# A change to a kernel

A Trainium2 kernel in raw Bass. Each change is traced through the code before it is run; then its result is given, and at the end why.

## The inputs

From the reference program:

~~~python
kernel_name = 'mk_cond_seq_d2_seqx_r8_b1f871'
~~~

The reference program's inputs, by name, type and shape:

~~~text
x: float32 [2, 512, 128]
cond_1024: float32 [2, 128]
L0_cond_norm1_w: float32 [128]
L0_cond_film1_w: float32 [128, 256]
L0_cond_film1_b: float32 [256]
L0_cond_q_w: float32 [128, 128]
L0_cond_q_b: float32 [128]
L0_cond_k_w: float32 [128, 128]
L0_cond_k_b: float32 [128]
L0_cond_v_w: float32 [128, 128]
L0_cond_v_b: float32 [128]
L0_cond_proj_w: float32 [128, 128]
L0_cond_proj_b: float32 [128]
L0_cond_norm2_w: float32 [128]
L0_cond_film2_w: float32 [128, 256]
L0_cond_film2_b: float32 [256]
L0_cond_mlp_w1: float32 [128, 512]
L0_cond_mlp_b1: float32 [512]
L0_cond_mlp_w2: float32 [512, 128]
L0_cond_mlp_b2: float32 [128]
L1_cond_W_ada: float32 [128, 128]
L1_cond_b_ada: float32 [128]
L1_cond_ln1_g: float32 [128]
L1_cond_ln1_b: float32 [128]
L1_cond_Wqkv: float32 [3072, 128]
L1_cond_qn_g: float32 [64]
L1_cond_qn_b: float32 [64]
L1_cond_kn_g: float32 [64]
L1_cond_kn_b: float32 [64]
L1_cond_Wout: float32 [128, 1024]
L1_cond_mlp_g: float32 [128]
L1_cond_mlp_b: float32 [128]
L1_cond_Wgate: float32 [8, 128]
L1_cond_fc1s: float32 [8, 512, 128]
L1_cond_b1s: float32 [8, 512]
L1_cond_fc2s: float32 [8, 128, 512]
L1_cond_b2s: float32 [8, 128]
~~~

## The kernel

This version passes the check below. Parts that the changes do not touch are left out, as marked.

~~~python
from contextlib import ExitStack
import concourse.bass as bass
from concourse import mybir
P = 128
F32 = mybir.dt.float32
F32R = mybir.dt.float32r
BF16 = mybir.dt.bfloat16
I32 = mybir.dt.int32
ALU = mybir.AluOpType
ACT = mybir.ActivationFunctionType
AX = mybir.AxisListType.X
BYTES = {F32: 4, F32R: 4, BF16: 2, I32: 4}
# ... lines 13 to 25 left out
def film_attention_then_expert_choice(
# ... lines 27 to 30 left out
    B, N, D = x.shape
    TOK = B * N
    TC = TOK // P
    NC = N // P
    HD = qn_g.shape[0]
    H = Wqkv.shape[0] // 3 // HD
    WC = Wqkv.shape[0] // P
    KC = H * HD // P
    HID = mlp_w1.shape[1]
    HC = HID // P
    E, DD, _ = fc1s.shape
# ... lines 42 to 45 left out
    PAIRS = 3
    RUN = 2 * PAIRS * B
    assert UNITS % RUN == 2 * PER
    EPS0, EPS1 = 1e-6, 1e-5
# ... lines 50 to 56 left out
    with ctx:
# ... lines 58 to 67 left out
        def sem(name):
            return ctx.enter_context(nc.semaphore(name))
        pair0 = ctx.enter_context(nc.psum_tensor("pair0", [P, 2, 512], F32))
        bank = [pair0[:, 0, :], pair0[:, 1, :]]
# ... lines 72 to 77 left out
        ident = keep("ident", [P, P])
# ... lines 79 to 94 left out
        wgate_T = keep("wgate_T", [P, E])
# ... lines 96 to 108 left out
        xn = early("xn", [P, TC, D])
# ... lines 110 to 115 left out
        x_mid = early("x_mid", [P, TC, D])
# ... lines 117 to 130 left out
        wgate = early("wgate", [E, D])
# ... lines 132 to 135 left out
        wqkv_raw = early("wqkv_raw", [P, WC, D])
# ... lines 137 to 153 left out
        v_s = loop("v_s", [P, 2 * PAIRS, NC, D + 1])
        kq32 = loop("kq32", [P, 2, N // 2])
        q_s = loop("q_s", [P, PAIRS, 2, N], F32R)
        k_s = loop("k_s", [P, PAIRS, 2, N], F32R)
        k_low = loop("k_low", [P, PAIRS, 2, N], F32R)
        q_shift = loop("q_shift", [P, PAIRS, 2, N], F32R)
# ... lines 160 to 197 left out
        w_rows = Area(area_start + 20 * E * D)("w_rows", [E, 2, N])
        w_slot = moe("w_slot", [P, E])
        early_in, late_in, film1_in, film2_in, wada_in, x_loaded, qkv_in, bcast_in, mlp_in, wqkv_in, wout_in, fc_in = (
            sem(n) for n in ("early_in", "late_in", "film1_in", "film2_in", "wada_in", "x_loaded", "qkv_in", "bcast_in", "mlp_in",
                             "wqkv_in", "wout_in", "fc_in"))
        proj_in = sem("proj_in")
        consts = sem("consts")
        act_step, dve_step, pool_step = sem("act_step"), sem("dve_step"), sem("pool_step")
        cols_T, cols_ready, cond_exp, silu_ready, film1_done, ada_done, affine_ready = (
            sem(n) for n in ("cols_T", "cols_ready", "cond_exp", "silu_ready", "film1_done",
                             "ada_done", "affine_ready"))
        norm_in, norm_sq, norm_ss, norm_rstd, norm_done, norm_T, h_act, h_dve, h_split = (
            sem(n) for n in ("norm_in", "norm_sq", "norm_ss", "norm_rstd", "norm_done", "norm_T",
                             "h_act", "h_dve", "h_split"))
        xpb_ready, xmb_ready = sem("xpb_ready"), sem("xmb_ready")
        qkv0_done, q0_ready, k0_ready, v0_ready = (
            sem(n) for n in ("qkv0_done", "q0_ready", "k0_ready", "v0_ready"))
        s0_done, max0_done, exp0_done, p0_ready, pT0_done, pT0_copied, o0_done, o0_copied, proj0_done, mid_ready = (
            sem(n) for n in ("s0_done", "max0_done", "exp0_done", "p0_ready", "pT0_done", "pT0_copied",
                             "o0_done", "o0_copied", "proj0_done", "mid_ready"))
        u0_done, gelu0_done, y0_done = sem("u0_done"), sem("gelu0_done"), sem("y0_done")
        wT_done, wT_copied, w_split = (sem(n) for n in ("wT_done", "wT_copied", "w_split"))
        centring_ready, centre_ready = sem("centring_ready"), sem("centre_ready")
        qkv_done, sq_done, qk_taken, mean_ready, rstd_done, normed, v_placed = (
            sem(n) for n in ("qkv_done", "sq_done", "qk_taken", "mean_ready", "rstd_done", "normed", "v_placed"))
        kqT_done, kq_affine, highs_done, lows_done, q_hi_moved, split_done, o_normed = (
            sem(n) for n in ("kqT_done", "kq_affine", "highs_done", "lows_done", "q_hi_moved", "split_done",
                             "o_normed"))
        o_rec_done = sem("o_rec_done")
        sq_summed = sem("sq_summed")
# ... lines 228 to 234 stand in the diff
        tn_means, tn_ss, tn_scale, tn_done, tn_high, tn_diff, tn_split = (
            sem(n) for n in ("tn_means", "tn_ss", "tn_scale", "tn_done", "tn_high", "tn_diff", "tn_split"))
        digit_step, cmp_done, count_done = sem("digit_step"), sem("cmp_done"), sem("count_done")
        masks_ready, ranks_done, taken_ready, slots_done, slots_ready, hots_done, gate_split = (
            sem(n) for n in ("masks_ready", "ranks_done", "taken_ready", "slots_done", "slots_ready",
                             "hots_done", "gate_split"))
        fcT_done, fcT_copied = sem("fcT_done"), sem("fcT_copied")
        xg_done, xg_ready, wslot_done, wslot_ready, hotT_done, hotT_copied = (
            sem(n) for n in ("xg_done", "xg_ready", "wslot_done", "wslot_ready", "hotT_done",
                             "hotT_copied"))
        w_rows_done, w_rows_copied = sem("w_rows_done"), sem("w_rows_copied")
        sum_copied, sumT_done = sem("sum_copied"), sem("sumT_done")
        fc1_done, gelu_done, fc2_done, y_ready, sum_done, final_ready, stored = (
            sem(n) for n in ("fc1_done", "gelu_done", "fc2_done", "y_ready", "sum_done", "final_ready",
                             "stored"))
        def banks_of(p):
            return {1: pair0, 3: pair4}.get(p, pair) if isinstance(p, int) else pair
        def in_banks(p):
            return banks_of(p)[:, :, :].rearrange("p a (c w) -> p (a c) w", c=2)
        def piece_at(t, p_in, lo=0, hi=P):
            half = p_in % 2 * (N // 2)
            return t[lo:hi, p_in // 2 % PAIRS, :, half:half + N // 2]
        def kq_from(p):
            return kq_second[:, :, :] if isinstance(p, int) and p in (1, 3) else kq32[:, :, :]
        def turn_bank(p):
            return bank[3] if isinstance(p, int) and p < 2 else bank[1]
        def pair_free(p, p_in):
            return 4 * (p - 4) if p_in % 2 == 0 else 4 * (p - 5)
        def due(u, lo, hi):
            return not isinstance(u, int) or lo <= u <= hi
# ... lines 265 to 274 left out
        QK_BANKS, WOUT_BANKS, V_BANKS = 2 * KC // 4, KC // 4, H // 4
        W_BANKS = QK_BANKS + WOUT_BANKS + V_BANKS
        SPLITS = QK_BANKS + V_BANKS
        def weight_bank(n):
            return bank[7] if n < QK_BANKS + WOUT_BANKS else bank[5 + n % 2]
        def weight_part(t, n):
            if n < QK_BANKS:
                kind, h0 = (1, 0)[n * 4 // KC], n * 8 % H
                return t[:, h0:h0 + 8, kind * HD:kind * HD + HD]
            m = n - QK_BANKS - WOUT_BANKS
            h0 = m // 2 * 8
            return t[:, h0:h0 + 8, 2 * HD:2 * HD + D].rearrange("p (k t) d -> p t k d", t=2)[:, m % 2, :, :]
        def weight_psum(n):
            return weight_bank(n)[:, :].rearrange("p (h d) -> p h d", d=HD if n < QK_BANKS else D)
# ... lines 289 to 306 left out
        def _(sp):
            for dst, src in early_loads:
                sp.dma_start(dst, src).then_inc(early_in, 16)
            sp.dma_start(film1[:, :], film1_w).then_inc(film1_in, 16)
            for t, src in ((wq0, q_w), (wk0, k_w), (wv0, v_w)):
                sp.dma_start(t[:, :], src).then_inc(qkv_in, 16)
# ... lines 313 to 318 stand in the diff
            sp.dma_start(film2[:, :], film2_w).then_inc(film2_in, 16)
            sp.dma_start(wp0[:, :], proj_w).then_inc(proj_in, 16)
            sp.dma_start(w10[:, :], mlp_w1).then_inc(mlp_in, 16)
# ... lines 322 to 327 stand in the diff
            sp.dma_start(fc1_raw[:, :, :, :], fc1s.rearrange("e (c p) d -> p e c d", p=P)).then_inc(fc_in, 16)
            sp.dma_start(fc2_raw[:, :, :], fc2s.rearrange("e d h -> d e h")).then_inc(fc_in, 16)
            sp.dma_start(b2_all[:, :, :], b2s.unsqueeze(0).to_broadcast([P, E, D])).then_inc(fc_in, 16)
            for half in range(2):
                sp.wait_ge(final_ready, half + 1)
                sp.dma_start(out[half].rearrange("(c p) d -> p c d", p=P),
                             final[:, half * NC:half * NC + NC, :]).then_inc(stored, 16)
            sp.wait_ge(stored, 32)
        @block.gpsimd
        def _(pool):
            steps = [0]
            def link(ins):
                steps[0] += 1
                ins.then_inc(pool_step, 1)
                pool.wait_ge(pool_step, steps[0])
            link(pool.memset(ident[:, :], 0.0))
            pool.affine_select(out=ident[:, :], in_=ident[:, :], compare_op=ALU.not_equal, fill=1.0, base=0,
                               pattern=[[-1, P]], channel_multiplier=1).then_inc(consts, 1)
            pool.memset(minus_half[:, :], -0.5).then_inc(consts, 1)
            link(pool.memset(head_eps[:, :], HD * EPS1))
            link(pool.memset(ones_bf[:, :], 1.0))
# ... lines 349 to 353 left out
            link(pool.memset(centring[:, :], 0.0))
            link(pool.memset(centring[0:HD, 0:HD], -1.0 / HD))
            link(pool.memset(centring[HD:P, HD:P], -1.0 / HD))
            pool.tensor_tensor(centring[:, :], centring[:, :], ident[:, :], ALU.add).then_inc(centring_ready, 1)
            pool.wait_ge(centring_ready, 1)
            link(pool.tensor_scalar(minus_ident[:, :], ident[:, :], -1.0, None, ALU.mult))
            link(pool.memset(own_chunk[:, :, :], 0.0))
            link(pool.affine_select(out=own_chunk[:, :, :], in_=own_chunk[:, :, :], compare_op=ALU.not_equal, fill=1.0,
                                    base=0, pattern=[[-1, NC], [0, P]], channel_multiplier=1))
            def norm_scale(k, b, eps):
                pool.wait_ge(norm_ss, 2 * k + b + 1)
                at = slice(b * NC, b * NC + NC)
                link(pool.tensor_scalar(meansq[:, at], sumsq[:, at], 1.0 / D, eps, ALU.mult, ALU.add))
                pool.tensor_tensor(rstd[:, at], meansq[:, at], minus_half[:, at], ALU.pow).then_inc(norm_rstd, 1)
            norm_scale(0, 0, EPS0)
            norm_scale(0, 1, EPS0)
            pool.wait_ge(x_loaded, 16)
            pool.wait_ge(bcast_in, 48)
            pool.wait_ge(norm_done, 2)
# ... lines 373 to 385 stand in the diff
                                   mb0[:, :].unsqueeze(1).to_broadcast([P, NC, D]), ALU.add).then_inc(xmb_ready, 1)
            norm_scale(2, 0, EPS1)
            def piece_scale(p, p_in, lows_before):
                wait(pool, sq_summed, p + 1)
                wait(pool, lows_done, 2 * lows_before)
                wait(pool, rstd_done, p)
# ... lines 392 to 396 left out
                pool.tensor_tensor(qk_rstd[:, p_in % 2, :, :].rearrange("p c t -> p (c t)"),
                                   qk_ms[:, :, :].rearrange("p c t -> p (c t)"),
                                   minus_half[:, 0:2 * NC], ALU.pow).then_inc(rstd_done, 1)
            def piece_low(p, p_in, scales_before):
                wait(pool, highs_done, p + 1)
                wait(pool, rstd_done, scales_before)
                wait(pool, st_done, pair_free(p, p_in))
                for lo, dst in ((HD, q_s), (0, k_low)):
                    hi = lo + HD
                    pool.tensor_tensor(piece_at(dst, p_in, lo, hi), kq32[lo:hi, :, :],
                                       piece_at(k_s, p_in, lo, hi).bitcast(F32), ALU.subtract)\
                        .then_inc(lows_done, 1)
            def piece_norm(p, p_in):
                wait(pool, rstd_done, p + 1)
# ... lines 411 to 416 left out
            def time(u, r, head):
                if due(u, 0, UNITS - 3):
                    piece_norm(u + 2, r + 2)
                if due(u, 0, UNITS - 3):
# ... lines 421 to 441 stand in the diff
            link(pool.tensor_tensor(rstd[:, :], meansq[:, :], minus_half[:, :], ALU.pow))
            pool.tensor_tensor(shift[:, :], centre[:, :], rstd[:, :], ALU.mult).then_inc(tn_scale, 1)
# ... lines 444 to 450 stand in the diff
                   .then_inc(norm_sq, 1)
            square(x_in, 0)
            square(x_in, 1)
            act.wait_ge(cols_ready, 1)
            act.activation(silu[:, 0, :], cols[:, 0:B], ACT.Exp, scale=-1.0).then_inc(cond_exp, 1)
            def into_h(k):
# ... lines 457 to 459 left out
                act.activation(h_T[:, 0:N], bank[1][:, :], ACT.Identity, bias=affine[:, k, 1, 0:1],
                               scale=affine[:, k, 0, 0:1]).then_inc(h_act, 1)
            into_h(0)
            for b in range(B):
                act.wait_ge(qkv0_done, 3 * b + 2)
                act.activation(kT0[:, b * N:b * N + N], bank[5 + b][:, :], ACT.Identity, bias=col("k_b"))\
                   .then_inc(k0_ready, 1)
            def turned0(g):
                act.wait_ge(pT0_done, g + 1)
                wait(act, o0_done, g - 1)
                act.activation(pT0[:, g % 2, :, :].rearrange("p c n -> p (c n)"), bank[3 + g % 2][:, :],
                               ACT.Copy).then_inc(pT0_copied, 1)
            def copy_weights(n):
                act.wait_ge(wT_done, n + 1)
                if n < QK_BANKS or n >= QK_BANKS + WOUT_BANKS:
                    act.activation(weight_part(w_hi, n), weight_psum(n), ACT.Copy).then_inc(wT_copied, 1)
                else:
                    m = n - QK_BANKS
                    act.activation(wout_T[:, 4 * m:4 * m + 4, :].rearrange("p c d -> p (c d)"),
                                   weight_bank(n)[:, :], ACT.Copy).then_inc(wT_copied, 1)
            for g in range(TC):
# ... lines 481 to 486 left out
                if 1 <= g <= QK_BANKS + WOUT_BANKS:
                    copy_weights(g - 1)
            turned0(TC - 2)
            act.wait_ge(mid_ready, 1)
            square(x_mid, 0)
            turned0(TC - 1)
            act.wait_ge(exp0_done, TC)
            act.activation(table_call[:, 0:1], minus_half[:, 0:1], ACT.Gelu)
            copy_weights(QK_BANKS + WOUT_BANKS)
# ... lines 496 to 502 stand in the diff
                act.activation(u0[:, c, b * N:b * N + N], bank[3 + n % 2][:, :], ACT.Gelu,
# ... lines 504 to 517 stand in the diff
                               bank[1][:, half * (N // 2):(half + 1) * (N // 2)], ACT.Identity,
                               bias=affine[:, 2, 1, 0:1], scale=affine[:, 2, 0, 0:1]).then_inc(h_act, 1)
            act.activation(table_call[:, 0:1], minus_half[:, 0:1], ACT.Exp)
            def piece_square(p):
# ... lines 522 to 525 left out
            def piece_copy(p, p_in):
                wait(act, normed, p - 1)
                act.activation(qk_raw[:, p_in % 2, :, :], in_banks(p)[:, :, 0:2 * HD], ACT.Copy)\
                   .then_inc(qk_taken, 1)
            def piece_v(p, p_in):
                wait(act, pv_done, pair_free(p, p_in))
                heads, chunks = p_in // 2 % PAIRS * 2, p_in % 2 * 2
                act.activation(v_s[:, heads:heads + 2, chunks:chunks + 2, 0:D],
                               in_banks(p)[:, :, 2 * HD:2 * HD + D].rearrange("p (c h) d -> p h c d", h=2), ACT.Copy)\
                   .then_inc(v_placed, 1)
            def piece_affine(p):
# ... lines 537 to 542 stand in the diff
                wait(act, highs_done, p + 1)
                act.activation(piece_at(q_s, p_in, 0, HD), piece_at(k_s, p_in, HD, P).bitcast(F32), ACT.Copy)\
                   .then_inc(q_hi_moved, 1)
            def q_high_beside(p, p_in):
                wait(act, q_hi_moved, p + 1)
                wait(act, st_done, pair_free(p, p_in))
# ... lines 549 to 556 stand in the diff
                act.activation(piece_at(k_s, p_in, HD, P), piece_at(k_s, p_in, 0, HD).bitcast(F32), ACT.Copy)\
                   .then_inc(split_done, 1)
            def keys_exp(u, k):
                wait(act, st_done, 4 * u + k + 1)
                wait(act, pv_done, 4 * u + k - 1)
                act.activation(probs_T[:, k % 2, :], bank[2 + k % 2][:, :], ACT.Exp).then_inc(exp_done, 1)
            def time(u, r, head):
# ... lines 564 to 567 left out
                if isinstance(u, int) and u == 2:
# ... lines 569 to 579 left out
                    q_high(u + 2, r + 2)
                if back:
                    keys_exp(u - 1, 3)
                if turning:
# ... lines 584 to 599 stand in the diff
            act.wait_ge(norm_T, 6)
            for half in range(2):
                at = half * (N // 2)
                act.activation(h_T[:, N + at:N + at + N // 2], bank[2][:, at:at + N // 2], ACT.Identity,
# ... lines 604 to 624 left out
            for b in range(B):
# ... lines 626 to 629 left out
                if b == 0:
                    act.wait_ge(xaT_done, 1)
                    act.activation(xa_T[:, 0:N], bank[6], ACT.Copy).then_inc(xaT_act, 1)
# ... lines 633 to 639 left out
            def copy_experts(n):
                act.wait_ge(fcT_done, n + 1)
                dst = fc1_T[:, n, :] if n < E else fc2_T[:, n - E, :, :].rearrange("p c d -> p (c d)")
                act.activation(dst, bank[1 + n % 4][:, :], ACT.Copy).then_inc(fcT_copied, 1)
# ... lines 644 to 649 left out
            for half in range(2):
                at = slice(half * NC, half * NC + NC)
                act.wait_ge(tn_done, NC * (half + 1))
                act.activation(tn_hi[:, at, :], tn[:, at, :], ACT.Copy).then_inc(tn_high, 1)
# ... lines 654 to 683 left out
            act.activation(sum_T[:, 0:N], bank[7], ACT.Copy).then_inc(sum_copied, 1)
        @block.vector
        def _(dve):
            steps = [0]
            def link(ins):
                steps[0] += 1
                ins.then_inc(dve_step, 1)
                dve.wait_ge(dve_step, steps[0])
# ... lines 692 to 695 left out
            def scaled(k, b, src):
                dve.wait_ge(norm_rstd, 2 * k + b + 1)
                at = slice(b * NC, b * NC + NC)
                dve.tensor_tensor(xn[:, at, :], src[:, at, :], spread(rstd[:, at], [P, NC, D]), ALU.mult)\
                   .then_inc(norm_done, 1)
            def into_h(k):
                dve.wait_ge(norm_T, 2 * k + 2)
                dve.tensor_scalar(h_T[:, N:TOK], bank[2][:, :], affine[:, k, 0, 1:2], affine[:, k, 1, 1:2],
# ... lines 704 to 709 left out
            link(dve.tensor_scalar(silu[:, 0, :], silu[:, 0, :], 1.0, None, ALU.add))
            link(dve.reciprocal(silu[:, 1, :], silu[:, 0, :]))
            dve.tensor_tensor(silu[:, 2, :], silu[:, 1, :], cols[:, 0:B], ALU.mult).then_inc(silu_ready, 1)
            scaled(0, 0, x_in)
            def film_affine(k, film, fb, w):
                link(dve.tensor_scalar(affine[:, k, 0, :], film[:, 0:B], col(fb), 1.0, ALU.add, ALU.add))
                dve.tensor_scalar(affine[:, k, 0, :], affine[:, k, 0, :], col(w), None, ALU.mult)
                link(dve.tensor_scalar(affine[:, k, 1, :], film[:, B:2 * B], col(fb, 1), None, ALU.add))
# ... lines 718 to 720 left out
            scaled(0, 1, x_in)
            def late_cols():
                dve.wait_ge(cols_T, 2)
                link(dve.tensor_copy(cols[:, EARLY:NROWS], bank[0][:, 0:NROWS - EARLY]))
# ... lines 725 to 728 left out
            def late_affine():
# ... lines 730 to 733 left out
                link(dve.tensor_scalar(affine[:, 2, 1, :], bank[0][:, 8:8 + B], col("b_ada"), col("ln1_b"),
# ... lines 735 to 738 left out
            for b in range(B):
                dve.wait_ge(qkv0_done, 3 * b + 1)
                dve.tensor_scalar(qT0[:, b * N:b * N + N], bank[3 + b][:, :], col("q_b"), float(D) ** -0.5,
                                  ALU.add, ALU.mult).then_inc(q0_ready, 1)
                dve.wait_ge(qkv0_done, 3 * b + 3)
                dve.tensor_tensor(v0[:, b * NC:b * NC + NC, :],
                                  bank[(7, 0)[b]][:, :].rearrange("p (c d) -> p c d", d=D),
                                  vb0[:, :].unsqueeze(1).to_broadcast([P, NC, D]), ALU.add).then_inc(v0_ready, 1)
            def attended0(b):
                dve.wait_ge(o0_done, NC * (b + 1))
                dve.tensor_copy(oT0[:, b * N:b * N + N], bank[5 + b][:, :]).then_inc(o0_copied, 1)
            def batch_out0(b):
                dve.wait_ge(proj0_done, b + 1)
                dve.wait_ge(xpb_ready, 1)
                dve.tensor_tensor(x_mid[:, b * NC:b * NC + NC, :], x_in[:, b * NC:b * NC + NC, :],
                                  bank[(7, 0)[b]][:, :].rearrange("p (c d) -> p c d", d=D), ALU.add)\
                   .then_inc(mid_ready, 1)
            def weights_low(n):
                dve.wait_ge(wT_copied, n + 1)
                dve.tensor_tensor(weight_part(w_lo, n), weight_psum(n), weight_part(w_hi, n).bitcast(F32),
                                  ALU.subtract).then_inc(w_split, 1)
            for g in range(TC + 1):
                if g < TC:
# ... lines 762 to 775 stand in the diff
                    late_affine()
                if g == NC + 2:
                    attended0(0)
# ... lines 779 to 794 stand in the diff
                dve.wait_ge(xmb_ready, b + 1)
                link(dve.tensor_tensor(x_att[:, at, :], x_mid[:, at, :],
                                       bank[(7, 4)[b]][:, :].rearrange("p (c d) -> p c d", d=D), ALU.add))
                link(dve.tensor_reduce(centre[:, at], x_att[:, at, :], AX, ALU.add, negate=True))
            def split_h(lo, hi):
                at = slice(lo, hi)
                link(dve.tensor_copy(h_hi[:, at], h_T[:, at]))
                dve.tensor_tensor(h_lo[:, at], h_T[:, at], h_hi[:, at].bitcast(F32), ALU.subtract)\
                   .then_inc(h_split, 1)
            at = slice(0, NC)
            block_out(0)
# ... lines 806 to 812 stand in the diff
                split_h(half * (N // 2), (half + 1) * (N // 2))
            def piece_ss(p):
                wait(dve, sq_done, p + 1)
                wait(dve, mean_ready, p)
                dve.tensor_reduce(qk_ss[:, :, :], qk_sq[:, :, :, :], AX, ALU.add).then_inc(sq_summed, 1)
            def piece_norm(p, p_in):
                wait(dve, rstd_done, p + 1)
# ... lines 820 to 824 left out
            def piece_high(p, p_in):
                wait(dve, kq_affine, p + 1)
                wait(dve, st_done, pair_free(p, p_in))
                dve.tensor_copy(piece_at(k_s, p_in), kq_from(p)).then_inc(highs_done, 1)
            def low_here(p, lo, dst):
                wait(dve, highs_done, p + 1)
                return dve.tensor_tensor(piece_at(dst, p, lo, lo + HD), kq_from(p)[lo:lo + HD, :, :],
                                         piece_at(k_s, p, lo, lo + HD).bitcast(F32), ALU.subtract)
            def row_max(u, c):
                wait(dve, s_done, 4 * u + c + 1)
                if c == 0:
                    wait(dve, shift_done, u)
                dve.tensor_reduce(negmax[:, c:c + 1], bank[0][:, :], AX, ALU.max, negate=True).then_inc(max_done, 1)
# ... lines 838 to 844 stand in the diff
            def unit_out(u, r, half):
                if half == 0:
                    sums = pair4[:, :, 0:2 * (D + 1)].rearrange("p b (t w) -> p b t w", w=D + 1)[:, :, :, D:D + 1]
# ... lines 848 to 877 left out
            piece_ss(1)
            piece_norm(0, 0)
            block_out(1)
# ... lines 881 to 893 stand in the diff
            row_max(0, 1)
            dve.wait_ge(h_act, 6)
            split_h(N + N // 2, TOK)
# ... lines 897 to 909 left out
            low_here(3, HD, q_s).then_inc(q_low_done, 1)
# ... lines 911 to 920 left out
            dve.tensor_copy(xa_T[:, N:TOK], bank[6]).then_inc(xaT_dve, 1)
            logits = bank[7][:, 0:TC * E].rearrange("p (c e) -> p c e", e=E)
            dve.wait_ge(logits_done, 1)
            link(dve.tensor_reduce(gate_m[:, 0, :], logits, AX, ALU.max))
            dve.tensor_tensor(gate_x[:, :, :], logits, spread(gate_m[:, 0, :], [P, TC, E]), ALU.subtract)\
               .then_inc(logits_sub, 1)
            dve.wait_ge(gate_exp, 1)
            link(dve.tensor_reduce(gate_m[:, 0, :], gate_x[:, :, :], AX, ALU.add))
            link(dve.reciprocal(gate_m[:, 1, :], gate_m[:, 0, :]))
            link(dve.tensor_tensor(gate[:, :, :], gate_x[:, :, :], spread(gate_m[:, 1, :], [P, TC, E]), ALU.mult))
            over = lambda t: t.unsqueeze(1).to_broadcast([P, TC, E])
            counts = bank[0][:, 0:CANDS * E].rearrange("p (c e) -> p c e", e=E)
            INITS, OPS = 1 + 2 * CANDS, 7
            def settle(n, slot):
                done = INITS + OPS * n
                dve.wait_ge(digit_step, done - 1)
                for half in range(2):
                    at = slice(half * NC, half * NC + NC)
                    dve.tensor_tensor(at_least[:, at, :, :],
                                      gate[:, at, :].unsqueeze(2).to_broadcast([P, NC, CANDS, E]),
                                      cand[:, :, :].bitcast(F32).unsqueeze(1).to_broadcast([P, NC, CANDS, E]),
# ... lines 942 to 947 left out
                dve.tensor_tensor(next_base[:, :, :], next_offset[:, :, :],
                                  thr[:, :].unsqueeze(1).to_broadcast([P, CANDS, E]), ALU.bitwise_or)\
# ... lines 950 to 971 left out
            link(dve.tensor_copy(gate_r[:, :, :, 0], gate[:, :, :]))
            dve.tensor_tensor(gate_r[:, :, :, 1], gate[:, :, :], gate_r[:, :, :, 0].bitcast(F32), ALU.subtract)\
               .then_inc(gate_split, 1)
            dve.wait_ge(ranks_done, 1)
            link(dve.tensor_scalar(need[:, :], bank[0][:, 0:E], -1.0, float(CAP), ALU.mult, ALU.add))
            ranks = bank[0][:, 64:64 + TC * E].rearrange("p (c e) -> p c e", e=E)
            link(dve.tensor_tensor(rank[:, :, :], ranks, over(need[:, :]), ALU.is_lt))
            link(dve.tensor_tensor(rank[:, :, :], rank[:, :, :], ties[:, :, :], ALU.mult))
# ... lines 980 to 983 left out
            link(dve.scalar_tensor_tensor(out=slot_of[:, :, :].rearrange("p c e -> p (c e)"),
# ... lines 985 to 989 left out
            for c in range(TC):
                dve.tensor_tensor(onehot[:, c, :, :], iota_row[:, :].unsqueeze(1).to_broadcast([P, E, CAP]),
                                  spread(slot_of[:, c, :], [P, E, CAP]), ALU.is_equal).then_inc(hots_done, 1)
            def copy_weights(q):
                dve.wait_ge(w_rows_done, q + 1)
                dve.tensor_copy(w_rows[:, q, :], bank[7 - q][0:E, :]).then_inc(w_rows_copied, 1)
# ... lines 996 to 1002 left out
            copy_weights(0)
            for e in range(E):
# ... lines 1005 to 1007 left out
                link(dve.tensor_tensor(y_sum[:, e % 2, :], b2_all[:, e, :], bank[3 + e % 2][:, 0:D], ALU.add))
                link(dve.tensor_scalar(y_hi[:, e, :], y_sum[:, e % 2, :], w_slot[:, e:e + 1], None, ALU.mult))
                dve.scalar_tensor_tensor(out=y_lo[:, e, :], in0=y_sum[:, e % 2, :], scalar=w_slot[:, e:e + 1],
                                         in1=y_hi[:, e, :].bitcast(F32), op0=ALU.mult, op1=ALU.subtract)\
                   .then_inc(y_ready, 1)
                if e == 1:
                    copy_weights(1)
            dve.wait_ge(sum_done, 2)
            dve.wait_ge(sum_copied, 1)
            dve.tensor_copy(sum_T[:, N:TOK], bank[5][:, :]).then_inc(sum_copied, 1)
# ... lines 1018 to 1021 left out
                   .then_inc(final_ready, 1)
        @block.tensor
        def _(pe):
            def turn4(dst, srcs):
# ... lines 1026 to 1034 stand in the diff
                for part in range(2):
                    last = pe.matmul(dst[:, B * part:B * part + B], w[:, part * D:part * D + D],
# ... lines 1037 to 1042 stand in the diff
                pe.wait_ge(v0_ready, 2)
                pe.transpose(bank[0][:, 0:NROWS - EARLY], late_rows[:, :],
                             ident[0:NROWS - EARLY, 0:NROWS - EARLY])
                pe.transpose(bank[0][:, P:2 * P], wada[:, :], ident[:, :]).then_inc(cols_T, 1)
# ... lines 1047 to 1053 left out
            def turn_norm(k, b):
                pe.wait_ge(norm_done, 2 * k + b + 1)
                turn4(bank[1 + b], [xn[:, b * NC + c, :] for c in range(NC)])\
                    .then_inc(norm_T, 1)
            turn_norm(0, 0)
            turn_norm(0, 1)
# ... lines 1060 to 1062 left out
            for b in range(B):
                hb = h_T[:, b * N:b * N + N]
# ... lines 1065 to 1073 left out
            def scores0(g):
# ... lines 1075 to 1078 left out
                pe.matmul(bank[1 + g % 2][:, :], qT0[:, g * P:g * P + P], kT0[:, b * N:b * N + N],
                          start=True, stop=True).then_inc(s0_done, 1)
            def turn0(g):
# ... lines 1082 to 1085 left out
                turn4(bank[3 + g % 2], [p0[:, g % 2, c * P:c * P + P] for c in range(NC)]).then_inc(pT0_done, 1)
# ... lines 1087 to 1103 left out
            def make_weights(n):
                dst = weight_bank(n)
                if n == 0:
                    pe.wait_ge(wqkv_in, 16)
                    pe.wait_ge(v0_ready, 1)
                    pe.wait_ge(centring_ready, 1)
                elif n <= QK_BANKS + WOUT_BANKS:
                    pe.wait_ge(wT_copied, n)
                    pe.wait_ge(w_split, min(n, QK_BANKS))
                if n < QK_BANKS:
                    for c in range(4):
                        last = pe.matmul(dst[:, c * P:c * P + P], wqkv_raw[:, 4 * n + c, :], centring[:, :],
                                         start=True, stop=True)
                elif n < QK_BANKS + WOUT_BANKS:
                    if n == QK_BANKS:
                        pe.wait_ge(wout_in, 32)
                    at = (n - QK_BANKS) * 4
                    last = turn4(dst, [wout[:, (at + c) * P:(at + c + 1) * P] for c in range(4)])
                else:
                    m = n - QK_BANKS - WOUT_BANKS
                    if m < 2:
                        pe.wait_ge(o0_copied, m + 1)
                    else:
                        pe.wait_ge(w_split, QK_BANKS + m - 1)
                    for k in range(4):
                        h = m // 2 * 8 + 2 * k + m % 2
                        part = slice(h % 2 * HD, h % 2 * HD + HD)
                        last = pe.matmul(dst[:, k * D:k * D + D], wqkv_raw[part, 2 * KC + h // 2, :],
                                         wout_T[part, h // 2, :], start=True, stop=True)
                last.then_inc(wT_done, 1)
            for g in range(TC + 3):
# ... lines 1135 to 1143 left out
                    late_products()
                if 1 <= g <= QK_BANKS + WOUT_BANKS:
                    make_weights(g - 1)
                if g == NC + 3:
# ... lines 1148 to 1155 stand in the diff
                pe.matmul(bank[3 + n % 2][:, :], w10[:, c * P:c * P + P], h_T[:, b * N:b * N + N],
                          start=True, stop=True).then_inc(u0_done, 1)
            def down0(b, chunks):
                pe.wait_ge(gelu0_done, HC * (b + 1))
                pe.wait_ge(mid_ready, b + 1)
                for c in chunks:
                    for k in range(HC):
                        last = pe.matmul(bank[(7, 4)[b]][:, c * D:c * D + D],
                                         u0[:, k, (b * NC + c) * P:(b * NC + c + 1) * P], w20[:, k, :],
# ... lines 1165 to 1184 stand in the diff
            pe.wait_ge(wT_copied, W_BANKS + 1)
            def project(p, p_in, head):
                if not (isinstance(p, int) and p in (1, 3)):
                    taken = 3 if isinstance(p, int) and p == 4 else p
# ... lines 1189 to 1198 left out
            def turn_piece(p, p_in):
# ... lines 1200 to 1202 left out
                turn4(turn_bank(p), [qk_n[:, p_in % 2, 2 * c + h, :, :].rearrange("p t d -> p (t d)")
                                     for h in range(2) for c in range(2)]).then_inc(kqT_done, 1)
            def scores(u, r, c):
# ... lines 1206 to 1208 left out
                pair_at, h = r // 2 % PAIRS, r % 2
                pe.matmul(bank[0][:, :], q_s[:, pair_at, h, c * P:c * P + P], k_s[:, pair_at, h, :],
                          start=True, stop=True).then_inc(s_done, 1)
            def shifts(u, r):
                wait(pe, max_done, 4 * u + 4)
                if not (isinstance(u, int) and u == 0):
                    wait(pe, kq_affine, (u + 3) if due(u, 0, UNITS - 3) else UNITS)
                pe.transpose(bank[1][0:NC, 0:P], negmax[:, :], ident[:, :]).then_inc(shift_done, 1)
            def scores_T(u, r, k):
                pair_at, h, at = r // 2 % PAIRS, r % 2, slice(k * P, k * P + P)
                wait(pe, exp_done, 4 * u + k - 1)
                pe.matmul(bank[2 + k % 2][:, :], k_s[:, pair_at, h, at], q_s[:, pair_at, h, :], start=True, stop=False)
                if k == 0:
                    wait(pe, lows_done, 2 * (u + 2 - r % 2))
                    wait(pe, q_beside, u + 2 - r % 2)
                    wait(pe, shift_copied, u + 1)
                pe.matmul(bank[2 + k % 2][:, :], k_low[:, pair_at, h, at], q_shift[:, pair_at, h, :],
                          start=False, stop=True).then_inc(st_done, 1)
            def mix(u, r, k):
                wait(pe, exp_done, 4 * u + k + 1)
                if k == 0:
                    wait(pe, v_placed, 4 if isinstance(u, int) and u == 0 else u + 2 - r % 2)
                for c in range(NC):
                    if k == 0 and c % 2 == 0:
                        wait(pe, o_normed, 2 * u - 1 + c // 2)
                    last = pe.matmul(pair4[:, c // 2, c % 2 * (D + 1):(c % 2 + 1) * (D + 1)],
                                     probs_T[:, k % 2, c * P:c * P + P], v_s[:, r % (2 * PAIRS), k, :],
# ... lines 1236 to 1264 left out
                    shifts(u, r)
                if back:
                    mix(u - 1, r - 1, 3)
            project(0, 0, 0)
# ... lines 1269 to 1277 stand in the diff
            keep_busy(9)
            scores(0, 0, 0)
            turn_norm(2, 1)
            pe.wait_ge(kq_affine, 2)
            keep_busy(1, bank[3])
            scores(0, 0, 1)
            keep_busy(2, bank[3])
# ... lines 1285 to 1288 left out
            project(3, 3, 0)
            scores(0, 0, 3)
            keep_busy(2, bank[3])
# ... lines 1292 to 1298 stand in the diff
            scores(1, 1, 1)
            project(4, 4, 2)
            turn_piece(3, 3)
# ... lines 1302 to 1311 left out
            def turn_tokens(b):
# ... lines 1313 to 1315 left out
                turn4(bank[6], [x_att[:, b * NC + c, :] for c in range(NC)]).then_inc(xaT_done, 1)
            def logits(b):
                pe.wait_ge((xaT_act, xaT_dve)[b], 1)
                for c in range(b * NC, b * NC + NC):
                    last = pe.matmul(bank[7][:, c * E:c * E + E], xa_T[:, c * P:c * P + P], wgate_T[:, :],
# ... lines 1321 to 1327 left out
            def turn_experts(n):
# ... lines 1329 to 1331 left out
                turn4(bank[1 + n % 4], src).then_inc(fcT_done, 1)
            def tn_difference(q):
# ... lines 1334 to 1336 left out
                dst = bank[5 + q % 2][:, 0:2 * D]
                pe.matmul(dst, ident[:, :], tn[:, at, :].rearrange("p t d -> p (t d)"), start=True, stop=False)
                pe.matmul(dst, minus_ident[:, :], tn_hi[:, at, :].rearrange("p t d -> p (t d)"),
# ... lines 1340 to 1352 left out
            def before(at, mask, done):
                flat = lambda lo, hi: bank[0][:, at + lo * E:at + hi * E]
                pe.matmul(flat(0, TC), before_bf[:, :], mask[:, :, :].rearrange("p c e -> p (c e)"),
# ... lines 1356 to 1471 left out
~~~

## The check

Each version is built for the chip and then run in the instruction-level simulator with its race detector on. The run must end, and the outputs must be finite and agree with the reference within bounds. A version can fail by a data race, a semaphore race, a deadlock, NaN or inf, wrong values, a read of memory that it has not written, or a refusal by the build. The simulator fills memory that was never written with NaN and refuses most reads of bytes that still belong to an earlier tile.

## Change 1, to the kernel above

~~~diff
--- before.py
+++ after.py
@@ -228,7 +228,7 @@
         s_done, max_done, shift_done, shift_copied, st_done, exp_done, pv_done, q_beside = (
             sem(n) for n in ("s_done", "max_done", "shift_done", "shift_copied", "st_done", "exp_done", "pv_done",
                              "q_beside"))
-        tiles_ready, q_low_done = sem("tiles_ready"), sem("q_low_done")
+        first_slot_set, tiles_ready, q_low_done = sem("first_slot_set"), sem("tiles_ready"), sem("q_low_done")
         xaT_done, xaT_act, xaT_dve, logits_done, logits_sub, gate_exp, gate_ready = (
             sem(n) for n in ("xaT_done", "xaT_act", "xaT_dve", "logits_done", "logits_sub", "gate_exp",
                              "gate_ready"))
@@ -313,6 +313,7 @@
             for t, src in ((vb0, v_b), (pb0, proj_b), (mb0, mlp_b2)):
                 sp.dma_start(t[:, :], src.rearrange("(a d) -> a d", a=1).to_broadcast([P, D]))\
                   .then_inc(bcast_in, 16)
+            sp.dma_start(wqkv_raw[:, :, :], Wqkv.rearrange("(c p) d -> p c d", p=P)).then_inc(wqkv_in, 16)
             sp.dma_start(wada[:, :], W_ada).then_inc(wada_in, 16)
             for dst, src in late_loads:
                 sp.dma_start(dst, src).then_inc(late_in, 16)
@@ -322,6 +323,11 @@
             sp.dma_start(w20[:, :, :], mlp_w2.rearrange("(c p) d -> p c d", p=P)).then_inc(mlp_in, 16)
             sp.dma_start(wout[:, :], Wout).then_inc(wout_in, 16)
             sp.dma_start(wgate[:, :], Wgate).then_inc(wout_in, 16)
+            sp.wait_ge(first_slot_set, 2)
+            for t in (k_low, q_shift):
+                flat = t[HD:P, :, :, :].bitcast(F32).rearrange("p s h n -> p s (h n)")
+                sp.dma_start(flat[:, 1:PAIRS, :], flat[:, 0:1, :].to_broadcast([P - HD, PAIRS - 1, 2 * N]))\
+                  .then_inc(tiles_ready, 16)
             sp.wait_ge(qkv_done, 1)
             sp.wait_ge(h_split, 4)
             sp.wait_ge(wT_copied, W_BANKS + 1)
@@ -373,13 +379,14 @@
             bias = lambda t: t[:, :].unsqueeze(1).to_broadcast([P, TC, D])
             pool.tensor_tensor(x_in[:, :, :], x_in[:, :, :], bias(pb0), ALU.add).then_inc(xpb_ready, 1)
             pool.wait_ge(xpb_ready, 1)
-            link(pool.memset(k_low[HD:P, :, :, :].bitcast(F32), 0.0))
-            link(pool.memset(k_low[HD:HD + NC, :, :, :].bitcast(F32), 1.0))
-            link(pool.memset(q_shift[HD:P, :, :, :].bitcast(F32), 0.0))
-            pool.memset(v_s[:, :, :, D:D + 1], 1.0).then_inc(tiles_ready, 1)
-            norm_scale(1, 0, EPS0)
-            norm_scale(1, 1, EPS0)
+            link(pool.memset(k_low[HD:P, 0, :, :].bitcast(F32), 0.0))
+            link(pool.memset(v_s[:, :, :, D:D + 1], 1.0))
+            pool.memset(k_low[HD:HD + NC, 0, :, :].bitcast(F32), 1.0).then_inc(first_slot_set, 1)
+            pool.wait_ge(first_slot_set, 1)
+            pool.memset(q_shift[HD:P, 0, :, :].bitcast(F32), 0.0).then_inc(first_slot_set, 1)
+            pool.wait_ge(first_slot_set, 2)
             for b in range(B):
+                norm_scale(1, b, EPS0)
                 at = slice(b * NC, b * NC + NC)
                 pool.wait_ge(norm_done, 3 + b)
                 pool.tensor_tensor(x_mid[:, at, :], x_mid[:, at, :],
@@ -421,21 +428,25 @@
                     piece_low(u + 2, r + 2, u + 3)
                 if due(u, 0, UNITS - 4):
                     piece_scale(u + 3, r + 3, u + 3)
+            def low_k(p):
+                pool.wait_ge(highs_done, p + 1)
+                pool.wait_ge(rstd_done, {0: 2, 1: 2, 3: 5}[p])
+                pool.tensor_tensor(piece_at(k_low, p, 0, HD), kq_from(p)[0:HD, :, :],
+                                   piece_at(k_s, p, 0, HD).bitcast(F32), ALU.subtract).then_inc(lows_done, 2)
             piece_scale(0, 0, 0)
             piece_scale(1, 1, 0)
             at = slice(NC, TC)
             pool.wait_ge(centre_ready, 1)
             pool.tensor_tensor(xn[:, at, :], x_att[:, at, :], spread(centre[:, at], [P, NC, D]), ALU.add)\
                 .then_inc(norm_in, 1)
+            low_k(0)
             norm_scale(2, 1, EPS1)
+            low_k(1)
             piece_scale(2, 2, 2)
             piece_scale(3, 3, 2)
             piece_low(2, 2, 4)
             piece_scale(4, 4, 3)
-            pool.wait_ge(highs_done, 4)
-            pool.wait_ge(rstd_done, 5)
-            pool.tensor_tensor(piece_at(k_low, 3, 0, HD), kq_from(3)[0:HD, :, :],
-                               piece_at(k_s, 3, 0, HD).bitcast(F32), ALU.subtract).then_inc(lows_done, 2)
+            low_k(3)
             every_time(pool, time)
             pool.wait_ge(tn_ss, TC)
             link(pool.tensor_scalar(meansq[:, :], sumsq[:, :], 1.0 / D, EPS1, ALU.mult, ALU.add))
@@ -444,7 +455,6 @@
         @block.scalar
         def _(act):
             act.dma_start(x_in[:, :, :], x.rearrange("b (c p) d -> p (b c) d", p=P)).then_inc(x_loaded, 16)
-            act.dma_start(wqkv_raw[:, :, :], Wqkv.rearrange("(c p) d -> p c d", p=P)).then_inc(wqkv_in, 16)
             act.wait_ge(x_loaded, 16)
             def square(src, b):
                 act.activation(sq0[:, b * NC:b * NC + NC, :], src[:, b * NC:b * NC + NC, :], ACT.Square)\
@@ -496,7 +506,6 @@
             into_h(1)
             act.wait_ge(mid_ready, 2)
             square(x_mid, 1)
-            copy_weights(QK_BANKS + WOUT_BANKS + 1)
             def gelu0(n):
                 b, c = n // HC, n % HC
                 act.wait_ge(u0_done, n + 1)
@@ -504,14 +513,14 @@
                                bias=col("mlp_b1", c)).then_inc(gelu0_done, 1)
             for n in range(HC):
                 gelu0(n)
-            for n in range(QK_BANKS + WOUT_BANKS + 2, W_BANKS):
+            for n in range(QK_BANKS + WOUT_BANKS + 1, W_BANKS):
                 copy_weights(n)
-            act.wait_ge(wT_done, W_BANKS + 1)
-            act.activation(wgate_T[:, :], bank[6][:, 0:E], ACT.Copy).then_inc(wT_copied, 1)
             act.wait_ge(norm_in, 1)
             square(xn, 0)
             for n in range(HC, 2 * HC):
                 gelu0(n)
+            act.wait_ge(wT_done, W_BANKS + 1)
+            act.activation(wgate_T[:, :], bank[6][:, 0:E], ACT.Copy).then_inc(wT_copied, 1)
             act.wait_ge(norm_T, 5)
             for half in range(2):
                 act.activation(h_T[:, half * (N // 2):(half + 1) * (N // 2)],
@@ -537,6 +546,8 @@
                 wait(act, kqT_done, p + 1)
                 if not (isinstance(p, int) and p == 1):
                     wait(act, lows_done, 4 if isinstance(p, int) and p == 3 else 2 * p)
+                if isinstance(p, int) and p in (2, 3):
+                    act.wait_ge(q_low_done, p - 1)
                 act.activation(kq_from(p).rearrange("p h n -> p (h n)"), turn_bank(p)[:, :], ACT.Identity,
                                bias=col("kq_b"), scale=col("kq_g")).then_inc(kq_affine, 1)
             def q_high(p, p_in):
@@ -549,8 +560,8 @@
                 act.activation(piece_at(q_shift, p_in, 0, HD), piece_at(q_s, p_in, 0, HD).bitcast(F32), ACT.Copy)\
                    .then_inc(q_beside, 1)
             def k_high_beside(p, p_in):
-                if isinstance(p, int) and p == 3:
-                    act.wait_ge(q_low_done, 1)
+                if isinstance(p, int) and p in (0, 1, 3):
+                    act.wait_ge(q_low_done, min(p + 1, 3))
                 else:
                     wait(act, lows_done, 2 * p + 1)
                 wait(act, q_hi_moved, p + 1)
@@ -584,16 +595,16 @@
                     k_high_beside(u + 2, r + 2)
                 if arriving:
                     piece_v(u + 3, r + 3)
-            act.wait_ge(tiles_ready, 1)
+            act.wait_ge(tiles_ready, 32)
             for p in range(2):
                 piece_square(p)
                 piece_copy(p, p)
                 piece_v(p, p)
             piece_affine(0)
+            act.wait_ge(norm_in, 2)
+            square(xn, 1)
             q_high(0, 0)
             piece_affine(1)
-            act.wait_ge(norm_in, 2)
-            square(xn, 1)
             k_high_beside(0, 0)
             q_high(1, 1)
             k_high_beside(1, 1)
@@ -762,14 +773,14 @@
                     dve.wait_ge(s0_done, g + 1)
                     dve.tensor_reduce(soft0[:, g, 0:1], bank[1 + g % 2][:, :], AX, ALU.max, negate=True)\
                        .then_inc(max0_done, 1)
+                if 2 <= g <= QK_BANKS + 1:
+                    weights_low(g - 2)
                 if g:
                     k = g - 1
                     dve.wait_ge(exp0_done, k + 1)
                     link(dve.reciprocal(soft0[:, k, 2:3], soft0[:, k, 1:2]))
                     dve.tensor_scalar(p0[:, k % 2, :], p0[:, k % 2, :], soft0[:, k, 2:3], None, ALU.mult)\
                        .then_inc(p0_ready, 1)
-                if 2 <= g <= QK_BANKS + 1:
-                    weights_low(g - 2)
                 if g == 2:
                     late_cols()
                 if g == 4:
@@ -779,16 +790,14 @@
                 if g == NC + 4:
                     batch_out0(0)
             sum_squares(1, 0)
+            scaled(1, 0, x_mid)
             attended0(1)
-            scaled(1, 0, x_mid)
             batch_out0(1)
             weights_low(QK_BANKS + WOUT_BANKS)
             sum_squares(1, 1)
+            scaled(1, 1, x_mid)
             weights_low(QK_BANKS + WOUT_BANKS + 1)
-            scaled(1, 1, x_mid)
             into_h(1)
-            for n in range(QK_BANKS + WOUT_BANKS + 2, W_BANKS):
-                weights_low(n)
             def block_out(b):
                 at = slice(b * NC, b * NC + NC)
                 dve.wait_ge(y0_done, b + 1)
@@ -806,7 +815,9 @@
             link(dve.tensor_scalar(centre[:, at], centre[:, at], 1.0 / D, None, ALU.mult))
             dve.tensor_tensor(xn[:, at, :], x_att[:, at, :], spread(centre[:, at], [P, NC, D]), ALU.add)\
                .then_inc(norm_in, 1)
+            weights_low(QK_BANKS + WOUT_BANKS + 2)
             sum_squares(2, 0)
+            weights_low(QK_BANKS + WOUT_BANKS + 3)
             scaled(2, 0, xn)
             for half in range(2):
                 dve.wait_ge(h_act, 3 + half)
@@ -838,7 +849,7 @@
             def shift_row(u, r):
                 wait(dve, shift_done, u + 1)
                 if isinstance(u, int) and u == 0:
-                    dve.wait_ge(tiles_ready, 1)
+                    dve.wait_ge(tiles_ready, 32)
                 dve.tensor_tensor(q_shift[HD:HD + NC, r // 2 % PAIRS, r % 2, :].rearrange("p (c n) -> p c n", c=NC),
                                   bank[1][0:NC, 0:P].unsqueeze(1).to_broadcast([NC, NC, P]), own_chunk[:, :, :],
                                   ALU.mult).then_inc(shift_copied, 1)
@@ -881,13 +892,11 @@
             dve.tensor_scalar(centre[:, NC:TC], centre[:, NC:TC], 1.0 / D, None, ALU.mult).then_inc(centre_ready, 1)
             piece_norm(1, 1)
             piece_high(0, 0)
-            low_here(0, HD, q_s).then_inc(lows_done, 1)
-            low_here(0, 0, k_low).then_inc(lows_done, 1)
+            low_here(0, HD, q_s).then_inc(q_low_done, 1)
             sum_squares(2, 1)
             piece_high(1, 1)
-            low_here(1, HD, q_s).then_inc(lows_done, 1)
+            low_here(1, HD, q_s).then_inc(q_low_done, 1)
             scaled(2, 1, xn)
-            low_here(1, 0, k_low).then_inc(lows_done, 1)
             row_max(0, 0)
             dve.wait_ge(h_act, 5)
             split_h(N, N + N // 2)
@@ -1026,9 +1035,14 @@
                 for n, s in enumerate(srcs):
                     last = pe.transpose(dst[:, n * P:n * P + P], s, ident[:, :])
                 return last
+            def keep_busy(times, dst=bank[5]):
+                for _ in range(times):
+                    turn4(dst, [ident[:, :]] * 4)
             pe.wait_ge(consts, 1)
+            keep_busy(4)
             pe.wait_ge(early_in, 16 * len(early_loads))
             pe.transpose(bank[0][:, 0:EARLY], early_rows[:, :], ident[0:EARLY, 0:EARLY]).then_inc(cols_T, 1)
+            keep_busy(2)
             pe.wait_ge(cols_ready, 1)
             pe.wait_ge(film1_in, 16)
             def film_products(dst, w):
@@ -1037,6 +1051,7 @@
                                      cols[:, 0:B], start=True, stop=True)
                 return last
             film_products(bank[4], film1).then_inc(film1_done, 1)
+            keep_busy(1)
             def late_turns():
                 pe.wait_ge(late_in, 16 * len(late_loads))
                 pe.wait_ge(wada_in, 16)
@@ -1148,8 +1163,8 @@
                     pe.wait_ge(wT_copied, QK_BANKS + WOUT_BANKS)
                     proj0(0)
             make_weights(QK_BANKS + WOUT_BANKS)
+            turn_norm(1, 0)
             proj0(1)
-            make_weights(QK_BANKS + WOUT_BANKS + 1)
             def up0(n):
                 b, c = n // HC, n % HC
                 wait(pe, gelu0_done, n - 1)
@@ -1165,20 +1180,20 @@
                                          start=(k == 0), stop=(k == HC - 1))
                 if c == NC - 1:
                     last.then_inc(y0_done, 1)
-            turn_norm(1, 0)
             pe.wait_ge(mlp_in, 32)
             pe.wait_ge(h_act, 2)
             for n in range(HC):
                 up0(n)
+            make_weights(QK_BANKS + WOUT_BANKS + 1)
             turn_norm(1, 1)
             down0(0, range(NC))
             for n in range(QK_BANKS + WOUT_BANKS + 2, W_BANKS):
                 make_weights(n)
-            pe.wait_ge(w_split, SPLITS)
-            pe.transpose(bank[6][:, 0:E], wgate[:, :], ident[0:E, 0:E]).then_inc(wT_done, 1)
             pe.wait_ge(h_dve, 2)
             for n in range(HC, 2 * HC):
                 up0(n)
+            pe.wait_ge(w_split, SPLITS)
+            pe.transpose(bank[6][:, 0:E], wgate[:, :], ident[0:E, 0:E]).then_inc(wT_done, 1)
             turn_norm(2, 0)
             down0(1, range(NC // 2))
             pe.wait_ge(h_split, 1)
@@ -1269,9 +1284,6 @@
             pe.wait_ge(h_split, 2)
             project(1, 1, 0)
             down0(1, range(NC // 2, NC))
-            def keep_busy(times, dst=bank[5]):
-                for _ in range(times):
-                    turn4(dst, [ident[:, :]] * 4)
             turn_piece(0, 0)
             keep_busy(3)
             turn_piece(1, 1)
@@ -1292,7 +1304,7 @@
             shifts(0, 0)
             scores(1, 1, 0)
             keep_busy(1, bank[3])
-            pe.wait_ge(tiles_ready, 1)
+            pe.wait_ge(tiles_ready, 32)
             scores_T(0, 0, 0)
             turn_piece(2, 2)
             scores_T(0, 0, 1)
~~~

### Trace

1. Hunks in order.
 - `first_slot_set` is a new semaphore.
 - SP: the `wqkv_raw` load moves here from ACT. After `wait_ge(first_slot_set, 2)`, two broadcast DMAs go from slot 0 to slots 1..2 of `k_low` and `q_shift`, partitions HD..P, each `tiles_ready` +16.
 - Pool: memsets cover slot 0 only, and the `v_s` memset is linked. `norm_scale(1, b)` goes inside the b loop. `low_k(0)`, `low_k(1)`, `low_k(3)` each add 2 to `lows_done`.
 - ACT: `copy_weights(7)` moves (step 4 derives the counts) and the `wgate_T` copy goes after the gelus. `piece_affine` and `k_high_beside` gain `q_low_done` waits. `square(xn, 1)` moves up. `tiles_ready` becomes 32.
 - DVE: `weights_low` is reordered, `scaled(1, b)` comes earlier, the k lows are dropped, and the q lows increment `q_low_done`.
 - PE: `keep_busy` on bank 5 at the start; `turn_norm(1,0)`, `make_weights` and the wgate transpose move; `tiles_ready` becomes 32.

2. Slot fill. Pool's zero memset of `k_low[HD:P, 0]` is linked, so it is complete before the ones memset. The `v_s` column is linked between them. The ones memset raises `first_slot_set` to 1, Pool waits for it, and the `q_shift` memset raises it to 2. SP waits for 2, so both DMA sources are written. Source and destination are slot 0 and slots 1..2 of one tensor, with no shared bytes, both seen as F32, with dim 0 the 64 partitions and a contiguous last dim of 2N words. The Trainium skill lets a DMA source repeat, and the issue on SP has no cast. Could 32 on `tiles_ready` be met with one DMA unfinished? Only two DMAs increment it, 16 each, so 32 means both are complete.

3. Readers of those tiles. ACT waits 32 before `piece_v`, DVE before `shift_row(0)`, PE before `scores_T(0, 0, 0)`. The `v_s` ones reach them through `first_slot_set` and SP. `shift_row(0)` overwrites `q_shift` rows of slot 0, a DMA source, only after 32. `low_k` and `q_high_beside` write partitions 0..HD, apart from the DMA's HD..P. SP's wait stands before its wait on `qkv_done`, and Pool reaches count 2 from `xpb_ready`, `norm_done` 2 and loads issued earlier, so no cycle appears.

4. Weight order. PE now runs make 6, `turn_norm(1,0)`, `proj0(1)`, the first HC up0, make 7, `turn_norm(1,1)`, `down0(0)`, makes 8 and 9, the later up0, then the wgate transpose. These numbers take QK_BANKS 4, WOUT_BANKS 2, V_BANKS 4, as the four named V weights on DVE suggest. `turn_norm(1,0)` needs `norm_done` 3 from `scaled(1, 0)`, which DVE now issues before `attended0(1)`. That needs `norm_rstd` 3 and so `square(x_mid, 0)`, gated by `mid_ready` 1 and by `proj0(0)`, which precedes. This closes without `proj0(1)`. Bank 1 is free: DVE has passed `exp0_done` TC before `scaled(1, 0)`.

5. Does ACT's copy 7 after the gelus block DVE? DVE's `weights_low(7)` waits `wT_copied` 8. ACT reaches it after HC gelus, which need only up0, which needs `h_act` 2 from ACT itself. Make 7 needs `o0_copied` 2, from `attended0(1)`, already passed. `turn_norm(1,1)` needs `norm_done` 4, issued before `weights_low(7)`. DVE `into_h(1)` then needs `norm_T` 4. Make 8 waits `w_split` 5 (bank 5 read by low 6), make 9 waits 6 (bank 6 read by low 7). No cycle.

6. The rest of that stretch. DVE `block_out(0)` needs `y0_done` 1 and `xmb_ready` 1; Pool gives the latter after `norm_done` 3. `norm_in` 1 frees ACT's `square(xn, 0)`, issued after copies 8 and 9, whose makes precede the later up0. DVE lows 8 and 9 reach `w_split` 8. PE waits for that before overwriting bank 6 with wgate, so low 9's read is safe. ACT copies it after its gelus, and PE's `wait_ge(wT_copied, W_BANKS + 1)` stands before `project(0, 0, 0)`. Whether `x_att` shares bytes with a weight buffer, now that `block_out(0)` precedes lows 8 and 9, rests on area lines left out.

7. Pool loop. For b=0: `norm_scale(1,0)`, wait `norm_done` 3, add `mb0` into `x_mid` half 0. Its readers `square` and `scaled` are finished by then. For b=1: `norm_ss` 4 needs `mid_ready` 2 and `square(x_mid, 1)`, independent of that add. `norm_scale(2,0)` rewrites `rstd` half 0 after `norm_done` 3. Ordered.

8. DVE loop reorder: at trip g, `weights_low(g-2)` now precedes `p0_ready` for k=g-1. It needs ACT's copy g-2, at ACT trip g-1, and PE's make g-2, at PE trip g-1. ACT's remaining `turned0(TC-2)` and `turned0(TC-1)` after its loop suggest trip g-1 does `turned0(g-3)`. Make g-2 waits `w_split` g-2 from DVE trip g-1. PE's `turn0` within trip g-1 can at latest want k=g-2, given by DVE trip g-1. No wait needs the delayed k=g-1. The exact trip lines are left out.

9. Split pieces. `lows_done` is now fed by Pool alone: 2, 4 (pieces 0, 1), 5, 6 (`piece_low(2)`), 8 (piece 3). `piece_low(2)` waits `rstd_done` 4, after `piece_scale(2)` waited `lows_done` 4, so 5 can mean only piece 2's q low. `q_low_done` is 1, 2, 3 for pieces 0, 1, 3 on DVE; `k_high_beside` asks for 1, 2, 3. It overwrites `k_s[HD:P]` after the q low that reads it and after `q_hi_moved`.

10. Could `piece_affine(2)` overwrite `kq32` while a low is reading? It waits `lows_done` 4 and `q_low_done` 1, covering both readers of piece 0. For p=3, `kq_second` is covered by 4 and 2. `scores_T(0, 0, 0)` needs `lows_done` 4 before reading `k_low`. The q low of pieces 0 and 1 reaches PE through ACT, whose `k_high_beside` waited `q_low_done` before `split_done`. The waits inside `scores` are left out.

11. Cycle test here: Pool's `low_k(0)` waits `highs_done` 1, hence `piece_affine(0)`, which precedes ACT's `norm_in` 2 wait. Pool raised `norm_in` to 2 before `low_k(0)`. `norm_scale(2,1)` then needs DVE `sum_squares(2,1)`, fed by ACT's square, now ahead of `q_high(0, 0)`. `low_k(1)` waits `highs_done` 2, from `piece_affine(1)`, which needs `highs_done` 1 only. All resolve. Pool's operands are SBUF tiles, and `kq_from(3)` was already a Pool operand.

12. `keep_busy` early: it follows `consts`, reads only `ident`, fills exactly 512 columns of bank 5, and nobody reads that. The K products overwrite it later from the same engine; the Trainium skill says matmuls complete in program order. `wqkv_in` still gates `make_weights(0)`.

13. Forecast: no fault is found. The riskiest new access is the DMA fill of slots 1..2, closed by `sp.wait_ge(first_slot_set, 2)` and the three waits for 32. The remaining doubt is the left-out area layout and the omitted waits. A pass is expected.

Verdict before the run: it passes the check (chance of passing: 84 in 100).

### Result

The version passed the check. It also gave the right result on a Trainium2 chip.

## Why change 1 passed

A near version deadlocked:

~~~text
DeadlockException: Deadlock detected!
simulate(): machine quiescent with 7 timeline(s) still parked — deadlock:
  Core 0: PL waits for an instruction of its own.
  The program has branches, so an instruction said to be still to come may never run.
  Core 0: PL is stuck at I-297 (EventSemaphore, just before kernel.py:434): rstd_done (Sem161) is 2 and must be >= 3. PL I-305 (TensorTensor, kernel.py:404) would add 1, but comes 5 instructions after this wait, on the same engine; 17 more instructions would add to it.
[cut]
~~~

From that version to this one:

~~~diff
--- before.py
+++ after.py
@@ -431,5 +431,5 @@
             def low_k(p):
                 pool.wait_ge(highs_done, p + 1)
-                pool.wait_ge(rstd_done, min(p + 2, 5))
+                pool.wait_ge(rstd_done, {0: 2, 1: 2, 3: 5}[p])
                 pool.tensor_tensor(piece_at(k_low, p, 0, HD), kq_from(p)[0:HD, :, :],
                                    piece_at(k_s, p, 0, HD).bitcast(F32), ALU.subtract).then_inc(lows_done, 2)
~~~

The rule comes from the code and the near version's message: a queue stops at a wait, so a Pool wait may ask only for counts that earlier Pool instructions or other engines can supply. `rstd_done` is raised by Pool alone in the printed code, by `.then_inc(rstd_done, 1)` in `piece_scale`.

Pool runs `piece_scale(0, 0, 0)` and `piece_scale(1, 1, 0)`, then `low_k(0)`, `low_k(1)`, and only afterwards `piece_scale(2, 2, 2)`. At `low_k(1)` the count is therefore 2. `{0: 2, 1: 2, 3: 5}[p]` asks for 2, which is met. At `low_k(3)`, scales 0 to 4 have been issued and 5 is met.

The near version asked `min(p + 2, 5)`: 2 for p=0, 3 for p=1 and 5 for p=3. Only p=1 differs. The message matches: I-297 needs 3 and has 2, while I-305, which would add one, comes 5 instructions later on Pool. `piece_scale(2, 2, 2)` must also follow both lows, since it waits `lows_done` 4, so the third scale cannot arrive first.

The simulator and the chip run both passed this version. The near version on a chip: not run.

The trace in hindsight. The forecast was right, but the wait that decides the near version was not tested. Step 11 tests the right place, `low_k(1)`, yet checks only `highs_done`; the `rstd_done` value is never set against the two scales already issued. Step 9 covers 4 for `piece_low(2)` and not the 2, 2, 5 of `low_k`.

Step 11 is false in "which needs `highs_done` 1 only": `piece_affine(1)` itself waits `kqT_done` 2; `highs_done` 1 is waited for by `q_high(0, 0)`, ahead of it on ACT.

Steps 6, 8 and 10 leave points to omitted lines, the area layout, the trip lines and the waits in `scores`; step 8 also infers `turned0(g-3)`. The pass shows no failure from these in this version.

To carry over. When work moves onto an engine with a wait on a semaphore that the same engine raises, count the increments issued before each call, and check that a formula such as `min(p + 2, 5)` fits every call's place in the order.
